# A change to a kernel

A Trainium2 kernel in raw Bass. Each change is traced through the code before it is run; then its result is given, and at the end why.

## The inputs

From the reference program:

~~~python
kernel_name = 'mk_recurrent_d4_jaxref_r8_50ad0c'
~~~

The reference program's inputs, by name, type and shape:

~~~text
L0_attn_x: float32 [8, 512, 128]
L0_attn_A: float32 [128]
L0_attn_B_w: float32 [128, 128]
L0_attn_Wo: float32 [128, 128]
L0_attn_bo: float32 [128]
L0_ffn_router_w: float32 [8, 128]
L0_ffn_w1: float32 [8, 128, 512]
L0_ffn_w2: float32 [8, 512, 128]
L1_attn_A: float32 [32]
L1_attn_B: float32 [32, 128]
L1_attn_C: float32 [128, 32]
L1_attn_D: float32 [128]
L1_ffn_Wp1: float32 [128, 128]
L1_ffn_bp1: float32 [128]
L1_ffn_Wp2: float32 [128, 8]
L1_ffn_bp2: float32 [8]
L1_ffn_W1: float32 [8, 128, 256]
L1_ffn_b1: float32 [8, 256]
L1_ffn_W2: float32 [8, 256, 128]
L1_ffn_b2: float32 [8, 128]
L1_ffn_Wo: float32 [128, 128]
L1_ffn_bo: float32 [128]
L2_attn_Wq: float32 [128, 128]
L2_attn_Wk: float32 [128, 32]
L2_attn_Wv: float32 [128, 32]
L2_attn_Wo: float32 [128, 128]
L2_ffn_gate_w: float32 [8, 128]
L2_ffn_gate_b: float32 [8]
L2_ffn_expert_w: float32 [8, 128, 128]
L2_ffn_expert_b: float32 [8, 128]
L3_attn_m1_in_w: float32 [128, 256]
L3_attn_m1_in_b: float32 [256]
L3_attn_m1_conv_w: float32 [128, 1, 4]
L3_attn_m1_conv_b: float32 [128]
L3_attn_m1_ssm_w: float32 [128, 32]
L3_attn_m1_ssm_b: float32 [32]
L3_attn_m1_A: float32 [32, 32]
L3_attn_m1_B: float32 [32]
L3_attn_m1_C: float32 [32]
L3_attn_m1_D: float32 [128]
L3_attn_m1_out_w: float32 [128, 128]
L3_attn_m1_out_b: float32 [128]
L3_attn_m2_in_w: float32 [128, 256]
L3_attn_m2_in_b: float32 [256]
L3_attn_m2_conv_w: float32 [128, 1, 4]
L3_attn_m2_conv_b: float32 [128]
L3_attn_m2_ssm_w: float32 [128, 32]
L3_attn_m2_ssm_b: float32 [32]
L3_attn_m2_A: float32 [32, 32]
L3_attn_m2_B: float32 [32]
L3_attn_m2_C: float32 [32]
L3_attn_m2_D: float32 [128]
L3_attn_m2_out_w: float32 [128, 128]
L3_attn_m2_out_b: float32 [128]
L3_attn_c1_w: float32 [64, 128, 3]
L3_attn_c1_b: float32 [64]
L3_attn_c4_w: float32 [64, 128, 1]
L3_attn_c5_w: float32 [128, 128, 3]
L3_attn_mem_p: float32 [32, 128]
L3_attn_mem_s: float32 [32, 128]
L3_attn_rp_w: float32 [128, 128]
L3_attn_rp_b: float32 [128]
L3_ffn_router_w: float32 [128, 8]
L3_ffn_wv: float32 [8, 128, 512]
L3_ffn_sv: float32 [8, 1, 512]
L3_ffn_w: float32 [8, 128, 512]
L3_ffn_s: float32 [8, 1, 512]
L3_ffn_w1: float32 [8, 512, 128]
L3_ffn_s1: float32 [8, 1, 128]
~~~

## The kernel

This version passes the check below. Parts that the changes do not touch are left out, as marked.

~~~python
import itertools
from contextlib import ExitStack
import numpy as np
import concourse.bass as bass
from concourse import mybir
ALU = mybir.AluOpType
ACT = mybir.ActivationFunctionType
AX_X = mybir.AxisListType.X
F32 = mybir.dt.float32
F32R = mybir.dt.float32r
U32 = mybir.dt.uint32
P = 128
NB, T, D = 8, 512, 128
NQ = T // P
# ... lines 15 to 29 left out
class Events:
    def __init__(self, sem, names, lanes=1):
        self.sem, self.lanes = sem, lanes
        self.place = {n: i for i, n in enumerate(names)}
        self.n = 0
    def one(self, name, lane=0):
        assert self.n % (len(self.place) * self.lanes) == self.place[name] * self.lanes + lane, name
        self.n += 1
        return self.sem, 1
    def at(self, name, rnd, lane=0):
        return self.sem, (rnd * len(self.place) + self.place[name]) * self.lanes + lane + 1
class Count:
    def __init__(self, sem):
        self.sem, self.n = sem, 0
    def one(self, by=1):
        self.n += by
        return self.sem, by
# ... lines 47 to 49 left out
SORTED = ("lg", "m0", "eq0", "c0", "e0", "s0", "lg2", "m1", "eq1", "c1", "e1", "s1", "sel", "less", "shift", "totT", "scan",
          "cnt", "nb", "ends", "base", "exc", "off", "spot", "p0", "q0", "p1", "q1", "slot", "after0", "past0", "after1",
          "past1", "last", "bid", "z")
ROUTER = {
    "masked": ("lg", "mx", "ix", "shift", "ixf", "sel2", "sel", "ps", "s0", "s2", "w"),
    "probs": ("lg", "mx", "ix", "shift", "ixf", "sel2", "sel", "z0", "z1", "p", "w"),
}
def build(nc, a, out):
    V, A, PE, G, S = nc.vector, nc.scalar, nc.tensor, nc.gpsimd, nc.sync
    ctx = ExitStack()
    def sem(name):
        return ctx.enter_context(nc.semaphore(name))
# ... lines 62 to 64 left out
    def tt(o, x, y, op):
        return V.tensor_tensor(o, x, y, op)
    def ts(o, x, s1, s2, op0, op1=None):
        return V.tensor_scalar(o, x, s1, s2, op0, op1) if op1 is not None else V.tensor_scalar(o, x, s1, s2, op0)
    def stt(o, x, s, y, op0, op1):
        return V.scalar_tensor_tensor(out=o, in0=x, scalar=s, in1=y, op0=op0, op1=op1)
    def mm(o, l, r, start=True, stop=True):
        return PE.matmul(o, l, r, start=start, stop=stop)
    def fence(*events):
        for eng in (PE, V, A, G, S):
            for ev in events:
                eng.wait_ge(ev.sem, ev.n)
    X = sb("X", [P, NB * NQ, D])
# ... lines 78 to 104 left out
        at = 0
# ... lines 106 to 112 left out
    def working(c, tag, names, ways):
        sets = []
        for k in range(ways):
            w = {n: sb(f"{n}_{k}_{tag}", [P, T], c=c) for n in names}
            for n, s in {"st": [P, NQ, 6], "mv": [P, NQ, 2], "rstd": [P, 2, NQ], "xn": [P, NQ, D],
                         "lg": [P, NQ, NE], "mx": [P, NQ, 8], "ixf": [P, NQ, 2], "sel": [P, NQ, NE],
# ... lines 119 to 129 left out
    def x_tiles(b):
        return X[:, b * NQ:(b + 1) * NQ, :]
    def bn_stats(w, b):
        for q in range(NQ):
            last = V.bn_stats(w["st"][:, q, :], X[:, b * NQ + q, :])
        return last
    def bn_aggr(w):
        for q in range(NQ):
            last = V.bn_aggr(w["mv"][:, q, :], w["st"][:, q, :])
        return last
    def normed(w, b):
        for q in range(NQ):
            last = ts(w["xn"][:, q, :], X[:, b * NQ + q, :],
                      w["mv"][:, q, 0:1], w["rstd"][:, 1, q:q + 1], ALU.subtract, ALU.mult)
        return last
    def variance(w):
        return G.tensor_scalar(w["rstd"][:, 0, :], w["mv"][:, :, 1], LN_EPS, None, ALU.add)
    def rootinv(w):
        return G.tensor_tensor(w["rstd"][:, 1, :], w["rstd"][:, 0, :], expo[:], ALU.pow)
# ... lines 149 to 152 left out
    def route(name, w, src, dst, bias=None, kind=""):
        lg, mx, ix, ixf, sel, sel2, ee, zz = (w[n] for n in ("lg", "mx", "ix", "ixf", "sel", "sel2", "ee", "zz"))
        if name == "lg":
            s = src[:, 0:NQ * NE].rearrange("p (q e) -> p q e", q=NQ)
            return V.tensor_copy(lg[:], s) if bias is None else tt(lg[:], s, bias, ALU.add)
        if name == "mx":
            for q in range(NQ):
                last = V.max(mx[:, q, :], lg[:, q, :])
            return last
        if name == "ix":
            for q in range(NQ):
                last = V.max_index(ix[:, q, :], mx[:, q, :], lg[:, q, :])
            return last
        if name == "shift":
            return tt(ee[:], lg[:], mx[:, :, 0:1].to_broadcast([P, NQ, NE]), ALU.subtract)
# ... lines 168 to 184 left out
        if name == "s1":
            return ts(zz[:, 2, :], zz[:, 2, :], 1e-9, None, ALU.add)
# ... lines 187 to 197 left out
    def sort_dve(s, renorm):
        ev, small, small8, XE_ = s["ev"], s["small"], s["small8"], s["XE"]
        lg, eq, cand, s0, s1, ee, selm, totT, incl, spot, rest = (
            s[n] for n in ("lg", "eq", "cand", "s0", "s1", "ee", "selm", "totT", "incl", "spot", "rest"))
# ... lines 202 to 205 left out
        def top(k, lg, before):
            m, e, one = small[:, k, :], small[:, 2 + k, :], (s0, s1)[k]
            V.wait_ge(*ev.at(before, 0))
            V.tensor_reduce(m, lg, AX_X, ALU.max).then_inc(*ev.one(f"m{k}"))
            yield
            V.wait_ge(*ev.at(f"m{k}", 0))
            tt(eq, lg, each(m), ALU.is_equal).then_inc(*ev.one(f"eq{k}"))
            yield
            V.wait_ge(*ev.at(f"eq{k}", 0))
            stt(cand, eq, -float(NE), iota8(NE), ALU.mult, ALU.add).then_inc(*ev.one(f"c{k}"))
# ... lines 216 to 224 left out
        V.tensor_copy(lg, s["lg_bank"][:, 0:NTT * NE].rearrange("p (i e) -> p i e", e=NE)).then_inc(*ev.one("lg"))
        yield
        yield from top(0, lg, "lg")
        stt(rest, s0, -3.0e38, lg, ALU.mult, ALU.add).then_inc(*ev.one("lg2"))
# ... lines 229 to 233 left out
        tt(small[:, 6, :], small[:, 1, :], small[:, 0, :], ALU.subtract).then_inc(*ev.one("less"))
        tt(ee, lg, each(small[:, 0, :]), ALU.subtract).then_inc(*ev.one("shift"))
# ... lines 236 to 256 left out
        tt(e8(2), e8(1), e8(0), ALU.subtract).then_inc(*ev.one("base"))
        tt(inc3, inc3, tot3, ALU.subtract).then_inc(*ev.one("exc"))
        yield
        V.wait_ge(*ev.at("exc", 0))
        stt(inc3, e8(2).unsqueeze(2).to_broadcast([P, NE, NTT]), float(P), inc3, ALU.mult, ALU.add
# ... lines 262 to 268 left out
        for k, one in enumerate((s0, s1)):
# ... lines 270 to 278 left out
        for half in range(2):
            ks = slice(half * 36, half * 36 + 36)
            tt(s["long"], rk("iota72")[:, ks].unsqueeze(2).to_broadcast([P, 36, NE]),
               e8(1).unsqueeze(1).to_broadcast([P, 36, NE]), ALU.is_ge).then_inc(*ev.one(f"after{half}"))
            yield
            V.wait_ge(*ev.at(f"after{half}", 0))
            V.tensor_reduce(bidf[:, ks], s["long"], AX_X, ALU.add).then_inc(*ev.one(f"past{half}"))
            yield
            V.wait_ge(*ev.at(f"past{half}", 0))
        ts(bidf[:], bidf[:], float(NE - 1), None, ALU.min).then_inc(*ev.one("last"))
# ... lines 289 to 298 left out
        if renorm:
            stt(small[:, 4, :], small[:, 4, :], 1e-9, small[:, 6, :], ALU.mult, ALU.add).then_inc(*ev.one("z1"))
            yield
            V.wait_ge(*ev.at("z1", 0))
            ts(small[:, 4, :], small[:, 4, :], 1.0, None, ALU.add).then_inc(*ev.one("z2"))
# ... lines 304 to 314 left out
    X_q = X[:].rearrange("p (b q) d -> p q b d", q=NQ)
# ... lines 316 to 359 left out
    xn0, xnT0, xf0, bx0, bxc0, lg0 = (sem(f"l0_{n}") for n in ("xn", "xnT", "xf", "bx", "bx_kept", "logits"))
    stats0, pow0, decay_sem, expo_sem = (sem(f"l0_{n}") for n in ("stats", "rstd", "decay", "expo"))
    chain_u, chain_h = sem("chain_u"), sem("chain_h")
    r0 = Events(sem("l0_router"), SORTED + ("z1", "z2", "iz", "g1"))
    x0 = Events(sem("l0_filled"), ("token", "h0"))
# ... lines 365 to 372 left out
    temps = ("lg", "eq", "cand", "s0", "s1", "ee", "selm", "spot", "rest")
# ... lines 374 to 388 left out
    def layer0_pe():
        PE.wait_ge(*c0_sem.now())
        for g in range(NQ):
            own = slice(g * P, (g + 1) * P)
# ... lines 393 to 399 left out
            for h in range(2):
# ... lines 401 to 403 left out
                mm(bank[2 + h][:].rearrange("p (b n) -> p b n", n=P), M["l0_bw"][:], XNT[:, half_tiles(h), own]
                   ).then_inc(bx0, 1)
            for b in range(NB):
                i = b * NQ + g
                last = mm(bank[4][:, i * NE:(i + 1) * NE], XNT[:, b, own], M["l0_rw"][:])
# ... lines 409 to 418 left out
        for i in range(NBLK + 3):
# ... lines 420 to 439 left out
            if j >= 0:
# ... lines 441 to 443 left out
                own = bass.ds(expert[j], 1)
                for f in range(HC):
                    last = mm(bank[6 + j % 2][:, 0:P], hT0[j % 2][:, f, :],
                              WB[:, own, f * D:(f + 1) * D].rearrange("p a n -> p (a n)"),
# ... lines 448 to 496 left out
    def layer0_dve():
        def stats(g, i):
            if g >= 2:
                V.wait_ge(stats0, 6 * (g - 1))
            for b in (2 * i, 2 * i + 1):
                last = V.bn_stats(st0[:, g % 2, b, :], X[:, b * NQ + g, :])
            last.then_inc(stats0, 1)
        def aggr(g, i):
            V.wait_ge(stats0, 6 * g + 4)
            for b in range(4 * i, 4 * i + 4):
                last = V.bn_aggr(mv0[:, g, b, :], st0[:, g % 2, b, :])
            last.then_inc(stats0, 1)
        def normed0(g, i):
            V.wait_ge(pow0, 2 * g + 2)
            for b in (2 * i, 2 * i + 1):
                last = ts(XE0[:, b * NQ + g, 0:D], X[:, b * NQ + g, :], mv0[:, g, b, 0:1], rstd0[:, g, 1, b:b + 1],
                          ALU.subtract, ALU.mult)
            last.then_inc(xn0, 1)
        def step(t):
# ... lines 516 to 521 left out
            stt(ub[:], HT[:, t - 1, :] if t else h0[:], decay[:, 1:2], BXT[:, t, :], ALU.mult, ALU.add
                ).then_inc(chain_u, 1)
        V.wait_ge(x_load[0], 16)
        for i in range(4):
            stats(0, i)
        for i in range(2):
            aggr(0, i)
        V.wait_ge(*c0_sem.now())
        ts(decay[:, 0:1], col(C_L0A), 10.0, None, ALU.min).then_inc(decay_sem, 1)
# ... lines 531 to 537 left out
        for t in range(FIRST):
            step(t)
            for i in range(4):
                if (g := quarter_at(t, i)) is not None:
                    V.wait_ge(x_load[g], 16)
                    stats(g, i)
                if (g := quarter_at(t, 8 + i)) is not None:
                    normed0(g, i)
            for i in range(2):
                if (g := quarter_at(t, 4 + i)) is not None:
                    aggr(g, i)
            if t >= SORT_AT:
                next(sorting, None)
        for i in range(SLOTS):
            for n, t in enumerate(slot_steps(i)):
# ... lines 553 to 559 left out
                if n == 2 and i < NBLK:
# ... lines 561 to 563 left out
                    ts(df0[:, i % YR:i % YR + 1], xb0[i % 4][:, D:D + 1], bidf0[:, i:i + 1], -1.0,
# ... lines 565 to 567 left out
    def layer0_pool():
# ... lines 569 to 571 left out
        for g in range(NQ):
            G.wait_ge(stats0, 6 * g + 6)
# ... lines 574 to 601 left out
    def fin0_pe():
# ... lines 603 to 605 left out
        for b in range(NB):
            for q in range(NQ):
                own = bank[b][:, q * D:(q + 1) * D]
                last = mm(own, HT[:, q * P:(q + 1) * P, b], M["l0_wo"][:])
# ... lines 610 to 626 left out
    def fin0_dve():
        def finish(b):
# ... lines 629 to 636 left out
            tt(x_tiles(b), x_tiles(b), sg, ALU.add).then_inc(x0_done, 1)
        V.wait_ge(*r0.at("g1", 0))
        for b in range(NB):
# ... lines 640 to 642 left out
            for q in range(NQ):
                last = stt(yk0[k][:, q, 0, :], yk0[k][:, q, 1, :], gate0[:, 1, b * NQ + q:b * NQ + q + 1],
# ... lines 645 to 663 left out
    for eng in (PE, V, A, G, S):
        eng.wait_ge(x0_done, NB)
    for eng in (PE, V, A, G):
        eng.wait_ge(*w1_sem.now())
        eng.wait_ge(scr_ready, 16)
    l1_rows = a["l1_w"].rearrange("p e n -> (p e) n")
    ph1 = ExitStack()
    sets1 = [{n: sb(f"{n}_{k}_l1", s, c=ph1) for n, s in
              {"st": [P, NQ, 6], "mv": [P, NQ, 2], "rstd": [P, 2, NQ], "xn": [P, NQ, D], "sT": [P, T], "t1": [P, T],
# ... lines 673 to 675 left out
    m1 = sb("m1", [P, 2, NB], c=ph1)
# ... lines 677 to 682 left out
    pe2 = Events(sem("l1_matmul"), ("xnT", "bx", "y", "f1a", "f1b", "f2", "f3", "pT"), NB)
    act2 = Events(sem("l1_act"), ("xf", "g0", "g1", "sg"), NB)
    xn2 = Events(sem("l1_norm"), ("stats", "aggr"))
    dve2 = Events(sem("l1_vector"), ("xn", "h", "s", "r", "f4", "f5", "p", "x"), NB)
    pick2 = Events(sem("l1_pick"), ("lg", "max", "eq", "cand", "ix", "rows", "oh", "bt", "b3"))
    pool2 = Events(sem("l1_pool"), ("var", "rstd"))
    wsel_load = [sem(f"l1_weights{k}") for k in range(NB // 2)]
    BATCHES = range(NB)
    def l1_pe():
        for k in BATCHES:
            PE.wait_ge(*dve2.at("xn", 0, k))
            turned(bank[k], lambda q: sets1[k]["xn"][:, q, :]).then_inc(*pe2.one("xnT", k))
# ... lines 695 to 700 left out
        PE.wait_ge(*pick2.at("lg", 0))
# ... lines 702 to 714 left out
        for k in BATCHES:
# ... lines 716 to 719 left out
            last.then_inc(*pe2.one("f2", k))
        for k in BATCHES:
            PE.wait_ge(*dve2.at("r", 0, k))
            mm(bank[k][:], M["l1_wo"][:], sets1[k]["t1"][:]).then_inc(*pe2.one("f3", k))
# ... lines 724 to 726 left out
    def l1_act():
# ... lines 728 to 730 left out
        for k in BATCHES:
            A.wait_ge(*pe2.at("xnT", 0, k))
# ... lines 733 to 744 left out
    def l1_dve():
        def xn(k):
            V.wait_ge(*pool2.at("rstd", k))
            normed(sets1[k], k).then_inc(*dve2.one("xn", k))
        for k in BATCHES:
            bn_stats(sets1[k], k).then_inc(*xn2.one("stats"))
            V.wait_ge(*xn2.at("stats", k))
            bn_aggr(sets1[k]).then_inc(*xn2.one("aggr"))
            if k >= 2:
                xn(k - 2)
        xn(NB - 2)
        xn(NB - 1)
        V.wait_ge(abar_sem, 2)
        V.wait_ge(ab_sem, 1)
        ts(ab[:], ab[:], abar[:, 1:2], None, ALU.mult).then_inc(ab_sem, 1)
        V.wait_ge(p_sem, 2)
        tt(lg1[:], bank[0][:, 64:64 + NB * NE].rearrange("p (b e) -> p b e", b=NB),
           M["l1_bp2"][:].unsqueeze(1).to_broadcast([P, NB, NE]), ALU.add).then_inc(*pick2.one("lg"))
        V.wait_ge(*pick2.at("lg", 0))
        V.tensor_reduce(m1[:, 0, :], lg1[:], AX_X, ALU.max).then_inc(*pick2.one("max"))
        V.wait_ge(*pick2.at("max", 0))
        tt(eq1[:], lg1[:], m1[:, 0, :].unsqueeze(2).to_broadcast([P, NB, NE]), ALU.is_equal).then_inc(*pick2.one("eq"))
        V.wait_ge(*pick2.at("eq", 0))
        stt(lg1[:], eq1[:], -float(NE), iota_up[:].to_broadcast([P, NB, NE]), ALU.mult, ALU.add
            ).then_inc(*pick2.one("cand"))
        V.wait_ge(*pick2.at("cand", 0))
        V.tensor_reduce(m1[:, 1, :], lg1[:], AX_X, ALU.min).then_inc(*pick2.one("ix"))
        V.wait_ge(*pick2.at("ix", 0))
        tt(rows1[:], m1[:, 1, :], rk("row8").to_broadcast([P, NB]), ALU.add).then_inc(*pick2.one("rows"))
        tt(oh1[:], iota[:, 0:1, :].to_broadcast([P, NB, NE]), m1[:, 1, :].unsqueeze(2).to_broadcast([P, NB, NE]),
# ... lines 775 to 787 left out
        for k in BATCHES:
            V.wait_ge(*pe2.at("y", 0, k))
            stt(sets1[k]["sT"][:], XNT[:, k, :], col(C_L1D), bank[k][:], ALU.mult, ALU.add).then_inc(*dve2.one("s", k))
        V.wait_ge(*pick2.at("b3", 0))
        for k in BATCHES:
            V.wait_ge(*pe2.at("f2", 0, k))
            ts(sets1[k]["t1"][:], bank[k][:], b3[:, k, 2:3], None, ALU.add).then_inc(*dve2.one("r", k))
        for k in BATCHES:
            V.wait_ge(*pe2.at("f3", 0, k))
            ts(sets1[k]["t1"][:], bank[k][:], col(C_L1BO), 0.3, ALU.add, ALU.mult).then_inc(*dve2.one("f4", k))
# ... lines 798 to 803 left out
        for k in BATCHES:
            V.wait_ge(*pe2.at("pT", 0, k))
            tt(x_tiles(k), x_tiles(k), tokens(bank[k][:]), ALU.add).then_inc(*dve2.one("x", k))
    def l1_pool():
        G.memset(ab[:], 1.0).then_inc(ab_sem, 1)
        for k in BATCHES:
            G.wait_ge(*xn2.at("aggr", k))
            variance(sets1[k]).then_inc(*pool2.one("var"))
            G.wait_ge(*pool2.at("var", k))
            rootinv(sets1[k]).then_inc(*pool2.one("rstd"))
# ... lines 814 to 829 left out
    wl = working(ph2, "l2", ("q1", "q2", "k1", "k2", "od", "rb", "ao"), 1)[0]
# ... lines 831 to 834 left out
    ex = sb("ex", [P, 8, T], c=ph2)
    O = sb("O", [P, 4, T], c=ph2)
    rc = sb("rc", [P, 2, 64], c=ph2)
    QS = [sb(f"QS_{k}", [P, 4, T], F32R, c=ph2) for k in range(2)]
    KS = [sb(f"KS_{k}", [P, T], F32R, c=ph2) for k in range(2)]
    VA = [sb(f"VA_{k}", [P, NQ, NG, 32], c=ph2) for k in range(2)]
    w8T = sb("w8T", [NE, T], c=ph2)
    gt = sb("gt", [P, NQ, D], c=ph2)
    th = [sb(f"th_{k}", [P, NQ, D], c=ph2) for k in range(2)]
    gx = [ST[:, 2 * q:2 * q + 2, :].rearrange("p b t -> p (b t)") for q in range(NQ)]
    gate_d = nc.dram_tensor("gate_d", [2, NQ, NE, P], F32, kind="Internal").ap()
    den_d = nc.dram_tensor("den_d", [2, NG, 4 * T], F32, kind="Internal").ap()
    rec_d = nc.dram_tensor("rec_d", [2, NG, 4 * T], F32, kind="Internal").ap()
    w2_sem = Count(sem("loaded_w2"))
    S.dma_start(cosq[:], a["rope_q"].rearrange("p (c n) -> p c n", c=2)).then_inc(*w2_sem.one(16))
    S.dma_start(cosk[:], a["rope_k"].rearrange("p (c n) -> p c n", c=2)).then_inc(*w2_sem.one(16))
    va_zero, va_ready, qs_zero = sem("attn_va_zero"), sem("attn_va_ready"), sem("attn_qs_zero")
    LEAD = 17
# ... lines 853 to 862 stand in the diff
        b, rest = divmod(h + LEAD - off, HALF)
        return b if rest == 0 and 0 <= b < NB else None
    def pair_at(h):
        return range(2 * h, 2 * h + 2) if 0 <= h < NH else range(0)
    sc_bank, se_bank, pv_bank, misc = bank[0:3], bank[3:6], bank[6], bank[7]
# ... lines 868 to 879 stand in the diff
    gx_load = [sem(f"gate_spread{q}") for q in range(NQ)]
    def misc_taken(item, b):
        return taken, place[item, b] + 1
    def attention_pe():
        def misc_at(h, item):
            b = batch_at(h, OFF[item])
            if b is not None and place[item, b]:
                PE.wait_ge(taken, place[item, b])
            return b
        for h in range(H0, H1):
            ns, js = pair_at(h), pair_at(h + LEAD)
            for n in ns:
                if n >= 3:
                    PE.wait_ge(ex_sem, n - 2)
                if n % 16 == 0:
                    PE.wait_ge(qm_load, 16 * (n // 16 + 1))
            for j in js:
                if j >= 3:
                    PE.wait_ge(mx_sem, j - 2)
                if j % TILES == 0:
                    PE.wait_ge(qs_load, 192 * (j // TILES + 1))
                    PE.wait_ge(*pool3.at("ks", j // TILES))
            for n in ns:
                b, r, kt, g = n // TILES, n // 16 % 4, n // 4 % 4, n % 4
                rows = slice(32 * g, 32 * g + 32)
                mm(se_bank[n % 3][:], KS[b % 2][rows, kt * P:(kt + 1) * P], QS[b % 2][rows, r, :]).then_inc(se_sem, 1)
            for j in js:
                b, r, q, g = j // TILES, j // 16 % 4, j // 4 % 4, j % 4
                rows = slice(32 * g, 32 * g + 24)
                mm(sc_bank[j % 3][:], QS[b % 2][rows, r, q * P:(q + 1) * P], KS[b % 2][rows, :]).then_inc(sc_sem, 1)
            s = (h - 3) // 2
            if h % 2 and 0 <= s < 16 * NB:
                b, kt = s // 16, s % 4
                PE.wait_ge(ex_sem, 4 * (s + 1))
                if kt == 0 and s >= 4:
                    PE.wait_ge(o_sem, s // 4)
                if s % 16 == 0:
                    PE.wait_ge(*misc_taken("v", b))
                for g in range(NG):
# ... lines 919 to 925 stand in the diff
            if (b := misc_at(h, "qs")) is not None:
                mm(misc[:], M["l2_q"][:, P:2 * P], XNT[:, b, :]).then_inc(made, 1)
            if (b := misc_at(h, "k")) is not None:
                mm(misc[:], M["l2_k"][:, 0:P], XNT[:, b, :]).then_inc(made, 1)
            if (b := misc_at(h, "ks")) is not None:
                mm(misc[:], M["l2_k"][:, P:2 * P], XNT[:, b, :]).then_inc(made, 1)
            if (b := misc_at(h, "v")) is not None:
                for q in range(NQ):
                    last = mm(misc[:, q * 32:(q + 1) * 32], XNT[:, b, q * P:(q + 1) * P], M["l2_v"][:])
                last.then_inc(made, 1)
            for r in range(4):
                if (b := misc_at(h, f"m{r}")) is not None:
                    PE.wait_ge(mx_sem, TILES * b + 16 * (r + 1))
                    PE.transpose(misc[0:16, 0:P], qmax[:, b % 2, r, :], ident[:]).then_inc(made, 1)
            if (b := misc_at(h, "lg")) is not None:
                for q in range(NQ):
                    last = mm(misc[:, q * NE:(q + 1) * NE], XNT[:, b, q * P:(q + 1) * P], M["l2_gw"][:])
                last.then_inc(made, 1)
            if (b := misc_at(h, "gT")) is not None:
                PE.wait_ge(*r2.at("w", b))
                for q in range(NQ):
                    last = PE.transpose(misc[0:NE, q * P:(q + 1) * P], wl["w8"][:, q, :], ident[:])
# ... lines 948 to 951 left out
                    for e in range(NE):
                        mm(misc[:, 0:D], gx[q][:, e * P:(e + 1) * P], M["l2_w"][:, e * D:(e + 1) * D],
                           start=(e == 0), stop=False)
                    mm(misc[:, 0:D], w8T[:, q * P:(q + 1) * P], M["l2_eb"][:], start=False).then_inc(made, 1)
            if (b := misc_at(h, "wo")) is not None:
                PE.wait_ge(ao_sem, b + 1)
                for q in range(NQ):
                    last = mm(misc[:, q * D:(q + 1) * D], wl["ao"][:, q * P:(q + 1) * P], M["l2_wo"][:])
                last.then_inc(made, 1)
    def attention_act():
        def misc_at(h, item):
            b = batch_at(h, OFF[item] + (item in LATE))
            if b is not None:
                A.wait_ge(made, place[item, b] + 1)
            return b
        for h in range(H0, H1):
            for n in pair_at(h):
                A.wait_ge(se_sem, n + 1)
# ... lines 970 to 977 stand in the diff
                    A.wait_ge(od_load, 64 * b)
                    A.wait_ge(den_out, 16 * b)
                A.copy(O[:, r, :], pv_bank[:]).then_inc(o_sem, 1)
            if (b := misc_at(h, "xnT")) is not None:
                A.copy(XNT[:, b, :], misc[:]).then_inc(taken, 1)
            if (b := misc_at(h, "v")) is not None:
                if b >= 2:
                    A.wait_ge(pv_sem, TILES * (b - 1))
                A.wait_ge(va_ready, 1)
                A.copy(VA[b % 2][:, :, :, 0:HD], misc[:, 0:P].rearrange("p (q g d) -> p q g d", q=NQ, g=NG)
                       ).then_inc(taken, 1)
            for r in range(4):
                if (b := misc_at(h, f"m{r}")) is not None:
                    i = 4 * b + r
# ... lines 992 to 998 stand in the diff
                if b:
                    A.wait_ge(made, place["f3", b - 1] + 1)
                    A.wait_ge(gate_out, 16 * b)
                A.copy(w8T[:], misc[0:NE, :]).then_inc(taken, 1)
# ... lines 1003 to 1014 stand in the diff
        def misc_at(h, item):
            b = batch_at(h, OFF[item] + (item in LATE))
            if b is not None:
                V.wait_ge(made, place[item, b] + 1)
            return b
        for h in range(H0, H1):
            for j in pair_at(h + LEAD):
                b, r, q, g = j // TILES, j // 16 % 4, j // 4 % 4, j % 4
# ... lines 1023 to 1036 stand in the diff
                tt(wl["q1"][:], misc[:], cosq[:, 0, :], ALU.mult).then_inc(taken, 1)
            if (b := misc_at(h, "qs")) is not None:
                tt(wl["q2"][:], misc[:], cosq[:, 1, :], ALU.mult).then_inc(taken, 1)
            if (b := misc_at(h, "k")) is not None:
                if b:
                    V.wait_ge(*pool3.at("ks", b - 1))
                stt(wl["k1"][:], misc[:], col(C_KONE), cosk[:, 0, :], ALU.add, ALU.mult).then_inc(taken, 1)
            if (b := misc_at(h, "ks")) is not None:
                tt(wl["k2"][:], misc[:], cosk[:, 1, :], ALU.mult).then_inc(taken, 1)
# ... lines 1046 to 1052 stand in the diff
                        V.wait_ge(*r2.at(steps2[i], b))
                    if name == "ps":
                        V.wait_ge(exp2, b + 1)
# ... lines 1056 to 1070 stand in the diff
                V.reciprocal(rc[:, 1, :], rc[:, 0, :]).then_inc(rec_sem, 1)
    SCALES = [(wt, n, e) for wt, n in zip(W3, ("l3_sv", "l3_s", "l3_s1")) for e in range(NE)]
    sc_load = [sem(f"scale_load{k}") for k in range(2)]
    sc_done = sem("scale_done")
    def scales_at(h, offs):
        for i, off in enumerate(offs):
            if (b := batch_at(h, off)) is not None:
                return range(3 * b + i, 3 * b + i + 1)
        return range(0)
    def attention_pool():
        G.memset(QS[0][:].bitcast(F32), 0.0).then_inc(qs_zero, 1)
        for h in range(H0, H1):
            for k in scales_at(h, (10, 13, 19)):
# ... lines 1084 to 1090 stand in the diff
                rootinv(wl).then_inc(*pool3.one("rstd"))
                if b == 0:
                    for k in range(2):
                        last = G.memset(VA[k][:], 0.0)
                    last.then_inc(va_zero, 1)
                    G.wait_ge(va_zero, 1)
# ... lines 1097 to 1103 stand in the diff
                if b:
                    G.wait_ge(qs_load, 192 * b)
                G.tensor_copy(qhl[:, 0, :], wl["q2"][:]).then_inc(*pool3.one("qhi"))
# ... lines 1107 to 1113 stand in the diff
                G.tensor_copy(khi[:], wl["k2"][:]).then_inc(*pool3.one("khi"))
                G.wait_ge(*pool3.at("khi", b))
                G.tensor_scalar(wl["k1"][:], khi[:].bitcast(F32), col(C_KLOW), None, ALU.mult
                                ).then_inc(*pool3.one("khm"))
                G.wait_ge(*pool3.at("khm", b))
                if b >= 2:
                    G.wait_ge(se_sem, TILES * (b - 1))
                G.tensor_tensor(KS[b % 2][:], wl["k2"][:], wl["k1"][:], ALU.add).then_inc(*pool3.one("ks"))
                if b == 0:
                    G.memset(QS[1][:].bitcast(F32), 0.0).then_inc(qs_zero, 1)
            for q in range(NQ):
                if (b := batch_at(h, (8, 11, 14, 17)[q])) is not None:
                    G.wait_ge(gx_load[q], 16 * (b + 1))
# ... lines 1127 to 1133 stand in the diff
                    G.wait_ge(*misc_taken("wo", b - 1))
                G.tensor_tensor(wl["ao"][:], wl["od"][:], wl["rb"][:], ALU.mult).then_inc(ao_sem, 1)
    def attention_sp():
        for h in range(H0, H1):
            for k in scales_at(h, (5, 9, 13)):
                wt, n, e = SCALES[k]
                if k >= 2:
                    S.wait_ge(sc_done, k - 1)
# ... lines 1142 to 1148 stand in the diff
                if b >= 2:
                    S.wait_ge(se_sem, TILES * (b - 1))
                for part, half in ((0, 0), (1, 1), (2, 0)):
                    for g in range(NG):
                        S.dma_start(QS[b % 2][32 * g + HD * part:32 * g + HD * (part + 1)].bitcast(F32)
# ... lines 1154 to 1164 stand in the diff
                S.dma_start(gate_d[b % 2].rearrange("q e t -> e q t"), w8T[:].rearrange("e (q t) -> e q t", q=NQ)
                            ).then_inc(gate_out, 16)
            for q in range(NQ):
                if (b := batch_at(h, (4, 6, 8, 11)[q])) is not None:
                    S.wait_ge(gate_out, 16 * (b + 1))
                    if b:
# ... lines 1171 to 1177 stand in the diff
                if b:
                    S.wait_ge(ao_sem, b)
                S.dma_start(den_d[b % 2], O[HD:P:32].rearrange("g r n -> g (r n)")).then_inc(den_out, 16)
# ... lines 1181 to 1197 stand in the diff
                                rec_d[b % 2, g:g + 1].to_broadcast([HD, 4 * T])).then_inc(rec_in, 16)
    attention_pe()
    attention_act()
    attention_dve()
    attention_pool()
# ... lines 1203 to 1209 stand in the diff
    lanes = [{n: sb(f"{n}_{k}", s, c=ph4) for n, s in
              {"pad": [P, T + 4], "cpad": [P, T + 2], "t1": [P, T], "yk": [P, NQ, 2, D]}.items()}
             for k in range(4)]
    for w in lanes:
        flat = w["yk"][:].rearrange("p q k d -> p (q k d)")
        w["u"], w["gs"] = flat[:, 0:T], flat[:, T:2 * T]
    hb = sb("hb", [P, T], c=ph4)
    pwT = sb("pwT", [P, 9, 2, P], c=ph4)
    cur = sb("cur", [P, 2, 2, 2, P], c=ph4)
    cst = [sb(f"cst{m}", [P, P], c=ph4) for m in range(2)]
    w6 = {n: sb(f"{n}_l3", s, c=ph4) for n, s in {"st": [P, 2, NQ, 6], "mv": [P, NTT, 2], "rstd": [P, 2, NTT]}.items()}
    gate = sb("gate", [P, 2, NTT], c=ph4)
    small = sb("small", [P, 8, NTT], c=ph4)
    small8 = sb("small8", [P, 6, NE], c=ph4)
    slot = sb("slot", [P, 2, NTT], U32, c=ph4)
    bidf = sb("bidf", [P, NBLK], c=ph4)
    bid = sb("bid", [P, NBLK], U32, c=ph4)
    xb = [sb(f"xb{k}", [P, D + 2], c=ph4) for k in range(4)]
    xT = [sb(f"xT{k}", [P, P], c=ph4) for k in range(2)]
# ... lines 1229 to 1241 left out
    dve6, xn6 = Events(sem("l3_norm_vector"), ("stats", "aggr")), sem("l3_xn")
    pool6 = Events(sem("l3_norm_pool"), ("var", "rstd"))
    xnT6, xf6, lg6, pw6, pwc6 = (sem(n) for n in ("l3_xnT", "l3_xf", "l3_logits", "l3_power", "l3_power_kept"))
    r6 = Events(sem("l3_router"), SORTED + ("iz", "g1"))
    exp6, ranks6 = sem("l3_exp"), sem("l3_ranks")
    zero6 = sem("l3_state_zero")
    sort3 = {n: split(temp(lane, tile)) for n, lane, tile in (
        ("lg", 0, "t1"), ("eq", 0, "u"), ("cand", 0, "gs"), ("s0", 1, "t1"), ("s1", 1, "u"), ("ee", 1, "gs"),
# ... lines 1250 to 1269 left out
    for eng in (PE, A, G):
        eng.wait_ge(filled, 1)
# ... lines 1272 to 1311 left out
    def norm3_dve():
        for b in range(NB):
            for q in range(NQ):
                last = V.bn_stats(w6["st"][:, b % 2, q, :], X[:, b * NQ + q, :])
            last.then_inc(*dve6.one("stats"))
            V.wait_ge(*dve6.at("stats", b))
            for q in range(NQ):
                last = V.bn_aggr(w6["mv"][:, b * NQ + q, :], w6["st"][:, b % 2, q, :])
            last.then_inc(*dve6.one("aggr"))
# ... lines 1321 to 1325 left out
    def normed3(b):
        V.wait_ge(*pool6.at("rstd", b))
        for q in range(NQ):
            i = b * NQ + q
            last = ts(XE[:, i, 0:D], X[:, i, :], w6["mv"][:, i, 0:1], w6["rstd"][:, 1, i:i + 1],
                      ALU.subtract, ALU.mult)
        last.then_inc(xn6, 1)
    def norm3_pool():
        for b in range(NB):
            G.wait_ge(*dve6.at("aggr", b))
            own = slice(b * NQ, b * NQ + NQ)
            G.tensor_scalar(w6["rstd"][:, 0, own], w6["mv"][:, own, 1], LN_EPS, None, ALU.add
                            ).then_inc(*pool6.one("var"))
            G.wait_ge(*pool6.at("var", b))
            G.tensor_tensor(w6["rstd"][:, 1, own], w6["rstd"][:, 0, own], expo[:], ALU.pow
                            ).then_inc(*pool6.one("rstd"))
# ... lines 1342 to 1352 left out
    pe7 = Events(sem("mixer_matmul"), sum((
        tuple(f"{n}{m}{l}" for n in ("xs", "gate") for l in LANES) + (f"ssm{m}",) + tuple(f"ks{m}{k}" for k in range(9))
        + tuple(f"c{m}{l}" for l in LANES) + tuple(f"out{m}{l}" for l in LANES) for m in range(2)), ())
        + tuple(f"{n}{l}" for n in ("c14", "c5", "sT") for l in LANES))
    act7 = Events(sem("mixer_act"), sum((
        tuple(f"{n}{m}{l}" for n in ("pad", "gs", "u") for l in LANES) for m in range(2)), ())
        + tuple(f"{n}{l}" for n in ("oc", "o5", "s") for l in LANES))
    dve7 = Events(sem("mixer_vector"), sum((
        tuple(f"cv{m}{l}{j}" for l in LANES for j in range(4)) + (f"hx{m}",) + tuple(f"h{m}{k}" for k in range(9))
        + tuple(f"{n}{m}{l}" for l in LANES for n in ("cu", "y", "x")) for m in range(2)), ())
        + tuple(f"s{l}" for l in LANES))
    WA3, WB3, WC3 = W3
    def mixer_pe(g):
        for m in range(2):
# ... lines 1367 to 1386 left out
            for k in range(9):
                o = 1 << k
                PE.wait_ge(*dve7.at(f"h{m}{k - 1}" if k else f"hx{m}", g))
                mm(bank[5][:, 0:T - o], pwT[:, k, m, :], hb[:, 0:T - o]).then_inc(*pe7.one(f"ks{m}{k}"))
# ... lines 1391 to 1450 left out
    def mixer_dve(g):
        for m in range(2):
            c = C_M[m]
            for l, j in itertools.product(LANES, range(4)):
                pad, t1 = lanes[l]["pad"], lanes[l]["t1"]
                if j == 0:
# ... lines 1457 to 1461 left out
                    last = ts(t1[:], pad[:, 0:T], col(c + C_CVW), None, ALU.mult)
                else:
                    V.wait_ge(*dve7.at(f"cv{m}{l}{j - 1}", g))
                    last = stt(t1[:], pad[:, j:j + T], col(c + C_CVW + j), t1[:], ALU.mult, ALU.add)
# ... lines 1466 to 1470 left out
            ts(hb[:], bank[4][:], col(c + C_SSB), col(c + C_BV), ALU.add, ALU.mult).then_inc(*dve7.one(f"hx{m}"))
            yield
            for k in range(9):
                o = 1 << k
                V.wait_ge(*pe7.at(f"ks{m}{k}", g))
# ... lines 1476 to 1478 left out
            for l in LANES:
                t1, u, gs = lanes[l]["t1"], lanes[l]["u"], lanes[l]["gs"]
                V.wait_ge(*pe7.at(f"c{m}{l}", g))
                stt(t1[:], bank[4 + l][:], col(c + C_DV), u, ALU.add, ALU.mult).then_inc(*dve7.one(f"cu{m}{l}"))
# ... lines 1483 to 1488 left out
                stt(dst, bank[4 + l][:], col(c + C_OB), XNT[:, 4 * g + l, :] if m == 0 else dst, ALU.add, ALU.add
# ... lines 1490 to 1503 left out
    def moe3_pe():
# ... lines 1505 to 1511 left out
        for i in range(NBLK + 3):
# ... lines 1513 to 1520 left out
            if 0 <= j < NBLK:
# ... lines 1522 to 1525 left out
                own = bass.ds(expert[j], 1)
                mm(bank[2][:], xT[j % 2][:], WB3[:, own, :].rearrange("p a n -> p (a n)")).then_inc(gate_m, 1)
                mm(bank[1][:], xT[j % 2][:], WA3[:, own, :].rearrange("p a n -> p (a n)")).then_inc(up_m, 1)
# ... lines 1529 to 1535 left out
            if j >= 0:
# ... lines 1537 to 1541 left out
                own = bass.ds(expert[j], 1)
                for f in range(HC):
                    last = mm(bank[0][:, P:2 * P], vyT[j % 2][:, f, :],
                              WC3[:, own, f * D:(f + 1) * D].rearrange("p a n -> p (a n)"),
# ... lines 1546 to 1584 left out
    def moe3_dve():
# ... lines 1586 to 1588 left out
        for i in range(NBLK + 3):
            if i < NBLK:
# ... lines 1591 to 1593 left out
                ts(df[:, i % YR:i % YR + 1], xb[i % 4][:, D:D + 1], bidf[:, i:i + 1], -1.0,
# ... lines 1595 to 1651 left out
    def store(b):
        S.wait_ge(x3, b + 1)
        S.dma_start(out[b].rearrange("(q p) d -> p q d", p=P), x_tiles(b)).then_inc(out_sem, 16)
# ... lines 1655 to 1664 left out
    def fin3_dve():
        def finish(b):
# ... lines 1667 to 1670 left out
            tt(x_tiles(b), x_tiles(b), tokens(w["t1"][:]), ALU.add).then_inc(x3, 1)
        for b in range(NB):
# ... lines 1673 to 1675 left out
            for q in range(NQ):
                last = stt(w["yk"][:, q, 0, :], w["yk"][:, q, 1, :], gate[:, 1, b * NQ + q:b * NQ + q + 1],
# ... lines 1678 to 1705 left out
def _lay_out(i):
# ... lines 1707 to 1714 left out
    for m in ("m1", "m2"):
# ... lines 1716 to 1720 left out
    low, one = np.zeros((NG, 32), np.float32), np.zeros((NG, 32), np.float32)
# ... lines 1722 to 1777 left out
~~~

## The check

Each version is built for the chip and then run in the instruction-level simulator with its race detector on. The run must end, and the outputs must be finite and agree with the reference within bounds. A version can fail by a data race, a semaphore race, a deadlock, NaN or inf, wrong values, a read of memory that it has not written, or a refusal by the build. The simulator fills memory that was never written with NaN and refuses most reads of bytes that still belong to an earlier tile.

## Change 1, to the kernel above

~~~diff
--- before.py
+++ after.py
@@ -853,10 +853,10 @@
     HALF = 32
     TILES = HALF * 2
     NH, NTILE = HALF * NB, TILES * NB
-    H0, H1 = -LEAD - 26, NH + LEAD + 20
-    OFF = {"xnT": -22, "q": -21, "qs": -19, "k": -17, "ks": -14, "lg": -12, "v": -6, "gT": -1, "m0": 9, "m1": 17,
-           "f0": 21, "f1": 23, "m2": 25, "f2": 27, "f3": 29, "m3": 33, "wo": LEAD + 50}
-    LATE = ("q", "qs", "k", "ks", "f0", "f1", "f2", "f3")
+    H0, H1 = -LEAD - 56, NH + LEAD + 24
+    OFF = {"xnT": -22, "q": -20, "qs": -18, "k": -15, "ks": -13, "lg": -11, "gT": 0, "v": 6, "m0": 8, "m1": 16,
+           "f0": 22, "m2": 24, "f1": 26, "f2": 28, "f3": 30, "m3": 34, "wo": LEAD + 51}
+    LATE = tuple(n for n in OFF if n not in ("m1", "lg"))
     place = {nb: i for i, (h, nb) in enumerate(sorted(
         (HALF * b + off, (n, b)) for n, off in OFF.items() for b in range(NB)))}
     def batch_at(h, off):
@@ -868,12 +868,13 @@
     sc_sem, se_sem, pv_sem, mx_sem, ex_sem, o_sem = (
         sem(n) for n in ("at_scores", "at_se", "at_pv", "at_max", "at_exp", "at_o"))
     made, taken = sem("misc_made"), sem("misc_taken")
-    dve3 = Events(sem("at_vector"), ("stats", "aggr", "xn"))
+    dve3, xn_sem = Events(sem("at_vector"), ("stats0", "stats1", "aggr")), sem("at_normed")
     pool3 = Events(sem("at_pool"), ("var", "rstd", "q3", "qhi", "qlo", "k3", "khi", "khm", "ks"))
     rec_sem, ao_sem = sem("at_rec"), sem("at_ao")
     qs_load, qm_load, den_out, den_in, rec_out, rec_in, od_load = (
         sem(n) for n in ("spread_q", "spread_max", "den_out", "den_in", "rec_out", "rec_in", "dense_o"))
     steps2 = ROUTER["masked"]
+    ROUTE_AT = (-10, -9, -8, -8, -7, -6, -6, -5, -5, -3)
     r2 = Events(sem("at_router"), steps2[1:])
     exp2, gated2, gate_out, th_sem, a_sem, x2_done = (
         sem(n) for n in ("at_router_exp", "at_gated", "gate_out", "at_tanh", "at_silu", "at_x"))
@@ -919,7 +920,7 @@
                     mm(pv_bank[32 * g:32 * g + 32, :], VA[b % 2][:, kt, g, :], ex[:, (4 * s + g) % 8, :],
                        start=(kt == 0), stop=(kt == NQ - 1)).then_inc(pv_sem, 1)
             if (b := misc_at(h, "xnT")) is not None:
-                PE.wait_ge(*dve3.at("xn", b))
+                PE.wait_ge(xn_sem, NQ * (b + 1))
                 turned(misc, lambda q: wl["xn"][:, q, :]).then_inc(made, 1)
             if (b := misc_at(h, "q")) is not None:
                 mm(misc[:], M["l2_q"][:, 0:P], XNT[:, b, :]).then_inc(made, 1)
@@ -970,8 +971,8 @@
                 if n >= 8:
                     A.wait_ge(pv_sem, n - 7)
                 A.activation(ex[:, n % 8, :], se_bank[n % 3][:], ACT.Exp, scale=SM_SCALE).then_inc(ex_sem, 1)
-            s = (h - 3) // 2
-            if h % 2 and s % 4 == 3 and 0 <= s < 16 * NB:
+            s = (h - 4) // 2
+            if h % 2 == 0 and s % 4 == 3 and 0 <= s < 16 * NB:
                 b, r = s // 16, s // 4 % 4
                 A.wait_ge(pv_sem, 4 * (s + 1))
                 if r == 0 and b:
@@ -992,7 +993,7 @@
                     if i >= 2:
                         A.wait_ge(qm_load, 16 * (i - 1))
                     A.activation(nm[:, i % 2, :], misc[0:16, 0:P], ACT.Identity, scale=-1.0).then_inc(taken, 1)
-            if (b := batch_at(h, -9)) is not None:
+            if (b := batch_at(h, -7)) is not None:
                 A.wait_ge(*r2.at("shift", b))
                 A.activation(wl["ee"][:], wl["ee"][:], ACT.Exp).then_inc(exp2, 1)
             if (b := misc_at(h, "gT")) is not None:
@@ -1003,12 +1004,12 @@
             for q in range(NQ):
                 if (b := misc_at(h, f"f{q}")) is not None:
                     if q == 0:
-                        A.wait_ge(a_sem, b)
+                        A.wait_ge(a_sem, 2 * b)
                     A.copy(gt[:, q, :], misc[:, 0:D]).then_inc(taken, 1)
-            if (b := batch_at(h, 31)) is not None:
+            if (b := batch_at(h, 32)) is not None:
                 A.wait_ge(*misc_taken("f3", b))
                 if b >= 2:
-                    A.wait_ge(x2_done, b - 1)
+                    A.wait_ge(x2_done, 2 * (b - 1))
                 A.activation(th[b % 2][:], gt[:], ACT.Tanh, scale=0.5).then_inc(th_sem, 1)
     def attention_dve():
         V.wait_ge(*w2_sem.now())
@@ -1023,14 +1024,19 @@
                 V.wait_ge(sc_sem, j + 1)
                 V.tensor_reduce(qmax[:, b % 2, r, 4 * g + q:4 * g + q + 1], sc_bank[j % 3][:], AX_X, ALU.max
                                 ).then_inc(mx_sem, 1)
-            if (b := batch_at(h, -26)) is not None:
-                bn_stats(wl, b).then_inc(*dve3.one("stats"))
-            if (b := batch_at(h, -25)) is not None:
-                V.wait_ge(*dve3.at("stats", b))
+            for half in range(2):
+                if (b := batch_at(h, half - 56)) is not None:
+                    for q in (2 * half, 2 * half + 1):
+                        last = V.bn_stats(wl["st"][:, q, :], X[:, b * NQ + q, :])
+                    last.then_inc(*dve3.one(f"stats{half}"))
+            if (b := batch_at(h, -54)) is not None:
+                V.wait_ge(*dve3.at("stats1", b))
                 bn_aggr(wl).then_inc(*dve3.one("aggr"))
-            if (b := batch_at(h, -23)) is not None:
-                V.wait_ge(*pool3.at("rstd", b))
-                normed(wl, b).then_inc(*dve3.one("xn"))
+            for q in range(NQ):
+                if (b := batch_at(h, q - 34)) is not None:
+                    V.wait_ge(*pool3.at("rstd", b))
+                    ts(wl["xn"][:, q, :], X[:, b * NQ + q, :], wl["mv"][:, q, 0:1], wl["rstd"][:, 1, q:q + 1],
+                       ALU.subtract, ALU.mult).then_inc(xn_sem, 1)
             if (b := misc_at(h, "q")) is not None:
                 if b:
                     V.wait_ge(*pool3.at("qlo", b - 1))
@@ -1046,7 +1052,7 @@
             if (b := misc_at(h, "lg")) is not None:
                 route("lg", wl, misc, None, M["l2_gb"][:].rearrange("p (q e) -> p q e", q=NQ)).then_inc(taken, 1)
             for i, name in enumerate(steps2[1:]):
-                if (b := batch_at(h, -11 + i // 2)) is not None:
+                if (b := batch_at(h, ROUTE_AT[i])) is not None:
                     if i == 0:
                         V.wait_ge(*misc_taken("lg", b))
                     else:
@@ -1056,15 +1062,20 @@
                     if name == "w" and b:
                         V.wait_ge(made, place["gT", b - 1] + 1)
                     route(name, wl, None, wl["w8"][:]).then_inc(*r2.one(name))
-            if (b := batch_at(h, 33)) is not None:
-                V.wait_ge(th_sem, b + 1)
-                stt(th[b % 2][:], th[b % 2][:], 1.0, gt[:], ALU.add, ALU.mult).then_inc(a_sem, 1)
+            for half in range(2):
+                if (b := batch_at(h, 34 + half)) is not None:
+                    V.wait_ge(th_sem, b + 1)
+                    own = th[b % 2][:, 2 * half:2 * half + 2, :]
+                    stt(own, own, 1.0, gt[:, 2 * half:2 * half + 2, :], ALU.add, ALU.mult).then_inc(a_sem, 1)
             if (b := misc_at(h, "wo")) is not None:
-                V.wait_ge(a_sem, b + 1)
+                V.wait_ge(a_sem, 2 * b + 2)
                 stt(th[b % 2][:], tokens(misc[:]), 0.5, th[b % 2][:], ALU.mult, ALU.mult).then_inc(taken, 1)
-                V.wait_ge(*misc_taken("wo", b))
-                tt(x_tiles(b), x_tiles(b), th[b % 2][:], ALU.add).then_inc(x2_done, 1)
-            if (b := batch_at(h, LEAD + 41)) is not None:
+            for half in range(2):
+                if (b := batch_at(h, LEAD + 53 + half)) is not None:
+                    V.wait_ge(*misc_taken("wo", b))
+                    own = X[:, b * NQ + 2 * half:b * NQ + 2 * half + 2, :]
+                    tt(own, own, th[b % 2][:, 2 * half:2 * half + 2, :], ALU.add).then_inc(x2_done, 1)
+            if (b := batch_at(h, LEAD + 43)) is not None:
                 V.wait_ge(den_in, 16 * (b + 1))
                 if b >= 2:
                     V.wait_ge(rec_out, 16 * (b - 1))
@@ -1084,7 +1095,7 @@
                 wt, n, e = SCALES[k]
                 G.wait_ge(sc_load[k % 2], 32 * (k // 2 + 1))
                 G.tensor_tensor(wt[:, e, :], wt[:, e, :], scb[:, k % 2, :], ALU.mult).then_inc(sc_done, 1)
-            if (b := batch_at(h, -24)) is not None:
+            if (b := batch_at(h, -40)) is not None:
                 G.wait_ge(*dve3.at("aggr", b))
                 variance(wl).then_inc(*pool3.one("var"))
                 G.wait_ge(*pool3.at("var", b))
@@ -1097,7 +1108,7 @@
                     for k in range(2):
                         last = G.memset(VA[k][:, :, :, HD:HD + 1], 1.0)
                     last.then_inc(va_ready, 1)
-            if (b := batch_at(h, -17)) is not None:
+            if (b := batch_at(h, -16)) is not None:
                 G.wait_ge(*misc_taken("qs", b))
                 G.tensor_tensor(wl["q2"][:], wl["q1"][:], wl["q2"][:], ALU.add).then_inc(*pool3.one("q3"))
                 G.wait_ge(*pool3.at("q3", b))
@@ -1107,7 +1118,7 @@
                 G.wait_ge(*pool3.at("qhi", b))
                 G.tensor_tensor(qhl[:, 1, :], wl["q2"][:], qhl[:, 0, :].bitcast(F32), ALU.subtract
                                 ).then_inc(*pool3.one("qlo"))
-            if (b := batch_at(h, -12)) is not None:
+            if (b := batch_at(h, -11)) is not None:
                 G.wait_ge(*misc_taken("ks", b))
                 G.tensor_tensor(wl["k2"][:], wl["k1"][:], wl["k2"][:], ALU.add).then_inc(*pool3.one("k3"))
                 G.wait_ge(*pool3.at("k3", b))
@@ -1127,7 +1138,7 @@
                     own = gx[q].rearrange("p (e t) -> p e t", e=NE)
                     G.tensor_tensor(own, own, XNT[:, b, q * P:(q + 1) * P].unsqueeze(1).to_broadcast([P, NE, P]), ALU.mult
                                     ).then_inc(gated2, 1)
-            if (b := batch_at(h, LEAD + 48)) is not None:
+            if (b := batch_at(h, LEAD + 49)) is not None:
                 G.wait_ge(rec_in, 64 * (b + 1))
                 G.wait_ge(od_load, 64 * (b + 1))
                 if b:
@@ -1142,7 +1153,7 @@
                 S.dma_start(wt[:, e, :], a[{"l3_sv": "l3_wv", "l3_s": "l3_w", "l3_s1": "l3_w1"}[n]][:, e, :]
                             ).then_inc(sc_load[k % 2], 16)
                 S.dma_start(scb[:, k % 2, :], a[n][e:e + 1].to_broadcast([P, T])).then_inc(sc_load[k % 2], 16)
-            if (b := batch_at(h, -15)) is not None:
+            if (b := batch_at(h, -14)) is not None:
                 S.wait_ge(*pool3.at("qlo", b))
                 if b < 2:
                     S.wait_ge(qs_zero, b + 1)
@@ -1154,11 +1165,11 @@
                                     .rearrange("d r n -> d (r n)"),
                                     qhl[32 * g:32 * g + 32, half, :].bitcast(F32)).then_inc(qs_load, 16)
             for r in range(4):
-                if (b := batch_at(h, OFF[f"m{r}"])) is not None:
+                if (b := batch_at(h, OFF[f"m{r}"] + 1)) is not None:
                     S.wait_ge(*misc_taken(f"m{r}", b))
                     S.dma_start(QS[b % 2][24:P:32, r, :].bitcast(F32), nm[:, (4 * b + r) % 2, :].bitcast(F32)
                                 ).then_inc(qm_load, 16)
-            if (b := batch_at(h, 0)) is not None:
+            if (b := batch_at(h, 1)) is not None:
                 S.wait_ge(*misc_taken("gT", b))
                 if b >= 2:
                     S.wait_ge(gx_load[NQ - 1], 16 * (b - 1))
@@ -1171,7 +1182,7 @@
                         S.wait_ge(made, place[f"f{q}", b - 1] + 1)
                     S.dma_start(gx[q], gate_d[b % 2, q:q + 1].rearrange("o e t -> o (e t)").to_broadcast([P, NE * P])
                                 ).then_inc(gx_load[q], 16)
-            if (b := batch_at(h, LEAD + 34)) is not None:
+            if (b := batch_at(h, LEAD + 35)) is not None:
                 S.wait_ge(o_sem, 4 * (b + 1))
                 if b >= 2:
                     S.wait_ge(den_in, 16 * (b - 1))
@@ -1181,17 +1192,17 @@
                 for g in range(NG):
                     S.dma_start(wl["od"][32 * g:32 * g + 32, :],
                                 O[32 * g:32 * g + HD].rearrange("d r n -> d (r n)")).then_inc(od_load, 16)
-            if (b := batch_at(h, LEAD + 37)) is not None:
+            if (b := batch_at(h, LEAD + 40)) is not None:
                 S.wait_ge(den_out, 16 * (b + 1))
                 if b:
                     S.wait_ge(rec_sem, b)
                 S.dma_start(rc[:, 0, :], den_d[b % 2].rearrange("g (x n) -> (g x) n", n=64)).then_inc(den_in, 16)
-            if (b := batch_at(h, LEAD + 42)) is not None:
+            if (b := batch_at(h, LEAD + 44)) is not None:
                 S.wait_ge(rec_sem, b + 1)
                 if b >= 2:
                     S.wait_ge(rec_in, 64 * (b - 1))
                 S.dma_start(rec_d[b % 2].rearrange("g (x n) -> (g x) n", n=64), rc[:, 1, :]).then_inc(rec_out, 16)
-            if (b := batch_at(h, LEAD + 45)) is not None:
+            if (b := batch_at(h, LEAD + 46)) is not None:
                 S.wait_ge(rec_out, 16 * (b + 1))
                 for g in range(NG):
                     S.dma_start(wl["rb"][32 * g:32 * g + 32, :],
@@ -1203,7 +1214,7 @@
     attention_sp()
     ph2.close()
     for eng in (PE, A, V, G, S):
-        eng.wait_ge(x2_done, NB)
+        eng.wait_ge(x2_done, 2 * NB)
         eng.wait_ge(sc_done, len(SCALES))
     ph4 = ExitStack()
     XE = sb("XE", [P, NTT, D + 2], c=ph4)
~~~

### Trace

1. The diff in order.
 - `H0`, `H1`, `OFF`, `LATE`: new schedule for the shared `misc` bank (bank 7), with more consumers one step late.
 - `dve3` becomes `stats0`, `stats1`, `aggr`; new `xn_sem`; new `ROUTE_AT`.
 - PE `xnT` waits on `xn_sem`.
 - ACT: the `O` copy moves to even h, the router exp to -7, `a_sem` and `x2_done` thresholds double, tanh goes to 32.
 - DVE: stats in halves at -56/-55, aggr -54, xn per q at -34..-31, silu product in halves, X add in halves at LEAD+53/54, reciprocal at LEAD+43.
 - Pool: -40, -16, -11, LEAD+49.
 - SP: -14, `OFF[m]+1`, 1, LEAD+35/40/44/46.
 - Final wait `x2_done, 2 * NB`.

2. The clock. `divmod(h + LEAD - off, HALF)` places batch b at o = h+17 = 32b+off. Row-max tiles j are at o = j//2, and exp tiles n at h = n//2, so batch b's exps start at o = 32b+17. Range: h = -73 gives o = -56, the first stats step. The last step is X half 1 of b=7, o = 224+71 = 295, h = 278, below H1 = 297. No step is dropped.

3. Do two `misc` items fall in one h, where `place` sorts by name? Residues mod 32: xnT 10, q 12, qs 14, k 17, ks 19, lg 21, gT 0, v 6, m0 8, m1 16, f0 22, m2 24, f1 26, f2 28, f3 30, m3 2, wo 4. All are distinct, so PE's issue order equals `place`.

4. Can PE's next item wait for a consumer that is itself behind PE? Gaps are at least 2 except m1 to k (16, 17) and lg to f0 (21, 22). Those two items are exactly the ones not in `LATE`, so they are consumed in their own h. PE at o=17 waits for an ACT copy at o=16, and ACT there needs exps whose scores PE issued at o=16, and otherwise earlier work. No cycle.

5. `v` moves from -6 to 6. Does the PV wait precede its producer? PV of batch b starts at h = 32b+3, which is o = 32b+20. PE makes v at o = 32b+6 and ACT copies it at 32b+7. For b=0: made at h=-11, awaited at h=3. The `VA[b % 2]` overwrite waits `pv_sem >= 64(b-1)`, whose last matmul sits at o = 32b-14. `va_ready` comes from Pool at o=-40. This closes.

6. Row maxima. m0 at 8 needs `mx_sem` 16, tiles reduced at o 0..7; m3 at 34 needs 64, done at 31. ACT copies land at 9, 16, 25, 35; SP sends at 9, 17, 25, 35. PE asks for `qm_load` at 17, 25, 33, 41. `nm` reuse waits `qm_load, 16 * (i - 1)`, and m3 of b-1 is sent at relative 3, before m0 of b at 9, so the counts stay in order.

7. Statistics. Is the assert in `Events.one` met? `dve3` runs -56, -55, -54, then -24 for the next batch: in order. `pool3` needs ks of b-1 (relative -43) before var of b (-40): it holds by three steps. Aggr waits only `stats1`; that completion follows `stats0` on a queue the Trainium skill's PSUM page calls strict FIFO for VectorE. `mv` of b is rewritten at relative -54 after xn of b-1 at -66..-63, by the aggr that waits for `stats1`, issued after those xn reads on the same queue. Pool's rewrite of `rstd` waits for aggr of b, issued after those xn reads.

8. `xn`: PE waits `4(b+1)`, reached by q=3 at -31, against the transpose at -22. Is the write for b ordered after PE's transpose of b-1 (relative -54)? DVE has already waited `made` for q of b-1, a later PE item, and the Trainium skill's TensorE page states matmuls complete in program order. Closed.

9. q/k path. DVE takes q at -19 and qs at -17; Pool is at -16; SP spreads at -14, and `se_sem >= 64(b-1)` is issued by PE at relative -16. k is taken at -14 and ks at -12, with Pool at -11. PE needs both at 0. `qhl` reuse waits for 192b; `q2` and `k1` reuse wait for qlo and ks of b-1.

10. Router. Steps mx..w run at -10,-9,-8,-8,-7,-6,-6,-5,-5,-3; lg is taken at -11. ACT exp at -7 waits for shift (-8); ps at -6 waits for `exp2`. The w before gT at 0 comes from -3. Both gT copy and gate_d DMA are at 1, with `misc_taken("gT", b)` between them. `w8T` is overwritten only after made f3 of b-1 (relative -2) and `gate_out, 16b`.

11. `gt` and `th`. Copies at 23, 27, 29, 31; tanh at 32; products at 34 and 35. The next batch's first `gt` copy waits `a_sem >= 2b`, both halves of b-1. Tanh into `th[b % 2]` waits `x2_done >= 2(b-1)`, both halves of b-2, finished at relative 7. The wo product at 69 waits `2b+2`. X halves at 70 and 71 wait for `misc_taken("wo", b)`, incremented by the 69 instruction. The slices 0:2 and 2:4 cover four tiles, shapes [P, 2, D] on both operands. Next statistics read other batches' X tiles.

12. `O` copy: h = 2s+4, so s=3 gives h=10, while PE's next kt=0 group is at h=11 and waits `o_sem >= 1`. For r=0 of b, ACT at o = 32b+27 needs od and den_out of b-1, sent by SP at relative 20. SP's `o_sem >= 4(b+1)` for b is at 52, after the last copy at 51.

13. Denominator chain: den_out 52, den_in 57, reciprocal 60, rec_out 61, rec_in 63, Pool ao 66, PE wo 68. Is `rc[:, 1]` rewritten while rec_out of b-1 reads it? SP waits `rec_out` 16b at rec_in of b-1 (relative 31) before issuing den_in of b (57), and DVE waits for that den_in. `od` and `rb` are guarded by `ao_sem, b`, met at relative 34. `ao` reuse waits for taken wo of b-1 (relative 37).

14. Finish: each engine waits for 16 = 2*8 increments of `x2_done`; no printed line keeps the old single count. Lines 948 to 951 are left out; the printed lines around them are unchanged.

15. Weighing: the riskiest new access is the split rewrite of `th` and `gt` with doubled counts; `A.wait_ge(a_sem, 2 * b)` and `A.wait_ge(x2_done, 2 * (b - 1))` close it. The later `v` is closed by LEAD in `batch_at`. No fault survives, so the forecast is a pass.

Verdict before the run: it passes the check (chance of passing: 88 in 100).

### Result

The version failed with a semaphore race.

~~~text
SemaphoreRace: SP (I-16446) increments semaphore 191:spread_max from 16 to 32 and is not ordered after PE (I-9233)'s wait for it >= 16, which can be met by SP (I-16439) (incremented it to 16) and also by this update: on hardware the wait may pass after either.
~~~

## Trying a fix

Semaphore 191, `spread_max`, is `qm_load`. SP's I-16439 is the m0 transfer of batch 0 and I-16446 its m1 transfer; PE's I-9233 is the wait for 16 before exp tile n=0, at h=0 (o=17). The change moved `"m1"` from 17 to 16, so PE transposes it one step before that wait. ACT's copy and SP's `misc_taken` therefore no longer lead back to the wait, and ACT's guard begins at i=2. SP may send m1 with m0 still unfinished, and mixed increments can fill 16. m2 at 24 (wait at 25) and the next m0 at 40 (wait at 41) have the same slip. A repair that keeps this one semaphore and these counts must order each later transfer after the PE wait or after the increments it counts. One SP wait for all earlier transfers covers every r and keeps the new schedule.

~~~diff
--- before.py
+++ after.py
@@ -1168,4 +1168,6 @@
                 if (b := batch_at(h, OFF[f"m{r}"] + 1)) is not None:
                     S.wait_ge(*misc_taken(f"m{r}", b))
+                    if b or r:
+                        S.wait_ge(qm_load, 16 * (4 * b + r))
                     S.dma_start(QS[b % 2][24:P:32, r, :].bitcast(F32), nm[:, (4 * b + r) % 2, :].bitcast(F32)
                                 ).then_inc(qm_load, 16)
~~~

Transfer i = 4b+r is now sent only after `qm_load` holds 16i, so it follows every increment that PE's wait for 16i or ACT's wait for a smaller count can use. The transfers awaited were sent at least six steps earlier by SP itself and need nothing later, so no cycle arises and no count changes. The other transfer semaphores read as ordered through `rec_sem`, `ao_sem`, `made` or SP's own waits. The remaining risk is a second fault hidden by the first. Chance of passing: 87 in 100.

The patched version passed the check.

The run confirms that one wait on SP for all earlier row-max transfers removes the race; the patched version was not run on a chip. It cures the fault and keeps the new offsets. It gives up overlap between row-max transfers, and is redundant for m3, whose transpose at 34 already follows PE's wait at 33. The forecast's list is incomplete: `sc_load` relies on `S.wait_ge(sc_done, k - 1)`, and `qs_load` on `pool3.at("qlo", b)`.

## Why change 1 failed

With equal DMA increments on one semaphore, an increment that a wait does not count is safe only after that wait, or after the increments it counts. Before the change, PE's program order gave the first: each transpose followed the wait.

The Trainium skill's DMA page gives the harm: with two DMAs in flight on one semaphore, a wait can pass before the first has landed. PE could then read a stale `QS` max row; the schedule gap may make this rare.

The trace in hindsight. Step 6 went wrong. It wrote "SP sends at 9, 17, 25, 35. PE asks for `qm_load` at 17, 25, 33, 41" and concluded "so the counts stay in order". It checked that each awaited DMA is sent early enough, but not that the following increment comes after the wait or after the increments that the wait counts. The coincidences at 17 and 25 were on the page, yet step numbers do not order different engines.

The same step accepted `qm_load, 16 * (i - 1)` as guarding `nm`. At i=2 PE had, before the change, already waited for 32 before transposing m2. In the failing version it had not, so m1's partial completions could count towards ACT's 16.

Step 15 ranked the `th` and `gt` rewrite as riskiest and missed this shared DMA semaphore.

To carry over. When a schedule offset moves the producer of a DMA that shares one counting semaphore with earlier DMAs, check that the DMA that increments past k is still issued, through program order and semaphores, after each wait for count k or after the completions that this wait counts. A position in another engine's loop orders nothing.
